# Starting counts of the store and logits semaphores in the router phase, and the waits that use them

A Trainium2 kernel in raw Bass, reviewed for correctness before it was run.

## The reference

~~~python
import numpy as np
import jax
import jax.numpy as jnp
def _softmax(x, axis=-1):
    return jax.nn.softmax(x, axis=axis)
def _gelu(x):
    return jax.nn.gelu(x, approximate=True)
def _silu(x):
    return jax.nn.silu(x)
def _sigmoid(x):
    return jax.nn.sigmoid(x)
def _layernorm(x, axis=-1, eps=1e-05):
    m = jnp.mean(x, axis=axis, keepdims=True)
    v = jnp.var(x, axis=axis, keepdims=True)
    return (x - m) / jnp.sqrt(v + eps)
def _scatter_add(tgt, idx, src, axis=0):
    return tgt.at[idx].add(src)
def _segment_sum(src, seg, n):
    return jax.ops.segment_sum(src, seg, n)
kernel_name = 'mk_flamingo_gated_d2_seqx_r8_864242'
def setup_inputs(seed: int=0):
    np.random.seed(seed)
    _w = jnp.asarray
    def _rec_inputs():
        import jax
        import jax.numpy as jnp
        _rk = jax.random.key(seed)
        x = 7.22e-05 + 1 * jax.random.normal(jax.random.fold_in(_rk, 1), (8, 256, 256), jnp.float32)
        _lenS = 256 - jax.random.randint(jax.random.fold_in(_rk, 7), (8,), 0, max(1, 256 // 4) + 1, jnp.int32)
        _lenS2 = 64 - jax.random.randint(jax.random.fold_in(_rk, 8), (8,), 0, max(1, 64 // 4) + 1, jnp.int32)
        _ctx_2048P = jax.random.normal(jax.random.fold_in(_rk, 11), (8, 16, 256), jnp.float32)
        _ctx_2048c = jax.random.dirichlet(jax.random.fold_in(_rk, 511), 0.3 * jnp.ones((16,), jnp.float32), (8, 64))
        _ctx_2048t = jnp.einsum('bsk,bkd->bsd', _ctx_2048c, _ctx_2048P)
        _ctx_2048t = _ctx_2048t * jax.lax.rsqrt(jnp.mean(jnp.square(_ctx_2048t)) + 1e-12) * 0.953939
        ctx_2048 = -0.000514642 + 1.00011 * (_ctx_2048t + 0.3 * jax.random.normal(jax.random.fold_in(_rk, 611), (8, 64, 256), jnp.float32))
        _validS = jnp.arange(256)[None, :] < _lenS[:, None]
        _validS2 = jnp.arange(64)[None, :] < _lenS2[:, None]
        _causal = jnp.tril(jnp.ones((256, 256), dtype=bool))
        mask_BxS2_bk0 = jnp.logical_not(jnp.broadcast_to(_validS2[:, :], (8, 64)))
        _g = jax.random.normal(jax.random.fold_in(_rk, 9001), (2, 2), jnp.float32)
        _g = jnp.sign(_g) * jnp.maximum(jnp.abs(_g), 1.0) + (_g == 0) * 1.0
        g_xattn = _g[0]
        g_ffn = _g[1]
        return (x, ctx_2048, mask_BxS2_bk0, g_xattn, g_ffn)
    x, ctx_2048, mask_BxS2_bk0, g_xattn, g_ffn = _rec_inputs()
    def _L0_xattn_setup():
        import jax, jax.numpy as jnp
        import numpy as np
        D_MODEL = 256
        NUM_HEADS = 16
        HEAD_DIM = D_MODEL // NUM_HEADS
        def _fq_sym(x, axis):
            s = jnp.max(jnp.abs(x), axis=axis, keepdims=True) / 127.0
            s = jnp.maximum(s, 1e-08)
            q = jnp.clip(jnp.round(x / s), -127.0, 127.0) * s
            return x + jax.lax.stop_gradient(q - x)
        def _fq_unsigned(x, axis):
            s = jnp.max(x, axis=axis, keepdims=True) / 255.0
            s = jnp.maximum(s, 1e-08)
            q = jnp.clip(jnp.round(x / s), 0.0, 255.0) * s
            return x + jax.lax.stop_gradient(q - x)
        key = jax.random.key(seed)
        ks = jax.random.split(key, 8)
        B, N, M, C = (2, 256, 64, D_MODEL)
        return {'x': jax.random.normal(ks[0], (B, N, C), jnp.float32), 'cond': jax.random.normal(ks[1], (B, M, C), jnp.float32), 'Wq': jax.random.normal(ks[2], (C, C), jnp.float32) * 0.02, 'bq': jnp.zeros((C,), jnp.float32), 'Wkv': jax.random.normal(ks[3], (C, 2 * C), jnp.float32) * 0.02, 'bkv': jnp.zeros((2 * C,), jnp.float32), 'Wp': jax.random.normal(ks[4], (C, C), jnp.float32) * 0.02, 'bp': jnp.zeros((C,), jnp.float32)}
    _L0_xattn_all = _L0_xattn_setup()
    _L0_xattn_in = {k: v for k, v in _L0_xattn_all.items() if k in ('Wq', 'bq', 'Wkv', 'bkv', 'Wp', 'bp')}
    del _L0_xattn_all
    def _L0_ffn_setup():
        import jax, jax.numpy as jnp
        import numpy as np
        EPS = 1e-05
        def _quant_weight(w):
            scale = jnp.mean(jnp.abs(w)) + EPS
            wq = jnp.clip(jnp.round(w / scale), -1.0, 1.0) * scale
            return w + jax.lax.stop_gradient(wq - w)
        def _quant_act(x):
            scale = jnp.maximum(jnp.max(jnp.abs(x), axis=-1, keepdims=True), EPS) / 127.0
            xq = jnp.clip(jnp.round(x / scale), -128.0, 127.0) * scale
            return x + jax.lax.stop_gradient(xq - x)
        def bitlinear(x, w):
            return jnp.einsum('bsi,oi->bso', _quant_act(x), _quant_weight(w))
        key = jax.random.key(seed)
        k1, k2, k3, k4 = jax.random.split(key, 4)
        d_model, d_ff = (256, 1024)
        B, S = (4, 256)
        x = jax.random.normal(k1, (B, S, d_model), dtype=jnp.float32)
        w_gate = jax.random.normal(k2, (d_ff, d_model), dtype=jnp.float32) * 0.02
        w_up = jax.random.normal(k3, (d_ff, d_model), dtype=jnp.float32) * 0.02
        w_down = jax.random.normal(k4, (d_model, d_ff), dtype=jnp.float32) * 0.02
        return {'x': x, 'w_gate': w_gate, 'w_up': w_up, 'w_down': w_down}
    _L0_ffn_all = _L0_ffn_setup()
    _L0_ffn_in = {k: v for k, v in _L0_ffn_all.items() if k in ('w_gate', 'w_up', 'w_down')}
    del _L0_ffn_all
    def _L1_xattn_setup():
        import jax, jax.numpy as jnp
        import numpy as np
        key = jax.random.key(seed)
        k1, k2, k3 = jax.random.split(key, 3)
        B, S, D, M = (8, 256, 256, 128)
        hidden_states = jax.random.normal(k1, (B, S, D), dtype=jnp.float32)
        memory_tokens = jax.random.normal(k2, (B, M, D), dtype=jnp.float32)
        memory_mask = jax.random.randint(k3, (B, M), 0, 2).astype(jnp.bool_)
        return {'hidden_states': hidden_states, 'memory_tokens': memory_tokens, 'memory_mask': memory_mask}
    _L1_xattn_all = _L1_xattn_setup()
    _L1_xattn_in = {k: v for k, v in _L1_xattn_all.items() if k in ()}
    del _L1_xattn_all
    def _L1_ffn_setup():
        import jax, jax.numpy as jnp
        import numpy as np
        D_MODEL = 256
        MLP_RATIO = 4
        TOP_K = 2
        N_EXPERTS = 8
        D_INT = D_MODEL * MLP_RATIO // TOP_K
        BATCH, SEQ = (2, 512)
        key = jax.random.key(seed)
        kx, kr, ki, ko = jax.random.split(key, 4)
        x = jax.random.normal(kx, (BATCH, SEQ, D_MODEL), dtype=jnp.float32)
        Wr = jax.random.normal(kr, (N_EXPERTS, D_MODEL), dtype=jnp.float32) * 0.02
        Win = jax.random.normal(ki, (N_EXPERTS, D_INT, D_MODEL), dtype=jnp.float32) * 0.02
        Wout = jax.random.normal(ko, (N_EXPERTS, D_MODEL, D_INT), dtype=jnp.float32) * 0.02
        return {'x': x, 'Wr': Wr, 'Win': Win, 'Wout': Wout}
    _L1_ffn_all = _L1_ffn_setup()
    _L1_ffn_in = {k: v for k, v in _L1_ffn_all.items() if k in ('Wr', 'Win', 'Wout')}
    del _L1_ffn_all
    return {'x': x, 'ctx_2048': ctx_2048, 'mask_BxS2_bk0': mask_BxS2_bk0, 'g_xattn': g_xattn, 'g_ffn': g_ffn, 'L0_xattn_Wq': _L0_xattn_in['Wq'], 'L0_xattn_bq': _L0_xattn_in['bq'], 'L0_xattn_Wkv': _L0_xattn_in['Wkv'], 'L0_xattn_bkv': _L0_xattn_in['bkv'], 'L0_xattn_Wp': _L0_xattn_in['Wp'], 'L0_xattn_bp': _L0_xattn_in['bp'], 'L0_ffn_w_gate': _L0_ffn_in['w_gate'], 'L0_ffn_w_up': _L0_ffn_in['w_up'], 'L0_ffn_w_down': _L0_ffn_in['w_down'], 'L1_ffn_Wr': _L1_ffn_in['Wr'], 'L1_ffn_Win': _L1_ffn_in['Win'], 'L1_ffn_Wout': _L1_ffn_in['Wout']}
def reference(x, ctx_2048, mask_BxS2_bk0, g_xattn, g_ffn, L0_xattn_Wq, L0_xattn_bq, L0_xattn_Wkv, L0_xattn_bkv, L0_xattn_Wp, L0_xattn_bp, L0_ffn_w_gate, L0_ffn_w_up, L0_ffn_w_down, L1_ffn_Wr, L1_ffn_Win, L1_ffn_Wout):
    import jax
    import jax.numpy as jnp
    def _L0_xattn_ref(x, cond, Wq, bq, Wkv, bkv, Wp, bp):
        import jax, jax.numpy as jnp
        import numpy as np
        D_MODEL = 256
        NUM_HEADS = 16
        HEAD_DIM = D_MODEL // NUM_HEADS
        def _fq_sym(x, axis):
            s = jnp.max(jnp.abs(x), axis=axis, keepdims=True) / 127.0
            s = jnp.maximum(s, 1e-08)
            q = jnp.clip(jnp.round(x / s), -127.0, 127.0) * s
            return x + jax.lax.stop_gradient(q - x)
        def _fq_unsigned(x, axis):
            s = jnp.max(x, axis=axis, keepdims=True) / 255.0
            s = jnp.maximum(s, 1e-08)
            q = jnp.clip(jnp.round(x / s), 0.0, 255.0) * s
            return x + jax.lax.stop_gradient(q - x)
        B, N, C = x.shape
        H, hd = (NUM_HEADS, HEAD_DIM)
        q = (x @ Wq + bq).reshape(1, B * N, H, hd)
        kv = (cond @ Wkv + bkv).reshape(1, -1, 2, H, hd)
        k, v = (kv[:, :, 0], kv[:, :, 1])
        scale = 1.0 / np.sqrt(hd).astype(np.float32)
        q = jnp.transpose(q * scale, (0, 2, 1, 3))
        k = jnp.transpose(k, (0, 2, 1, 3))
        v = jnp.transpose(v, (0, 2, 1, 3))
        q = _fq_sym(q, axis=-1)
        k = _fq_sym(k, axis=-1)
        v = _fq_sym(v, axis=2)
        attn = jnp.einsum('bhqd,bhkd->bhqk', q, k)
        attn = jax.nn.softmax(attn.astype(jnp.float32), axis=-1)
        attn = _fq_unsigned(attn, axis=-1)
        out = jnp.einsum('bhqk,bhkd->bhqd', attn, v)
        out = jnp.transpose(out, (0, 2, 1, 3)).reshape(B, N, C)
        return out @ Wp + bp
    def _L0_ffn_ref(x, w_gate, w_up, w_down):
        import jax, jax.numpy as jnp
        import numpy as np
        EPS = 1e-05
        def _quant_weight(w):
            scale = jnp.mean(jnp.abs(w)) + EPS
            wq = jnp.clip(jnp.round(w / scale), -1.0, 1.0) * scale
            return w + jax.lax.stop_gradient(wq - w)
        def _quant_act(x):
            scale = jnp.maximum(jnp.max(jnp.abs(x), axis=-1, keepdims=True), EPS) / 127.0
            xq = jnp.clip(jnp.round(x / scale), -128.0, 127.0) * scale
            return x + jax.lax.stop_gradient(xq - x)
        def bitlinear(x, w):
            return jnp.einsum('bsi,oi->bso', _quant_act(x), _quant_weight(w))
        gate = jax.nn.sigmoid(bitlinear(x, w_gate))
        up = bitlinear(x, w_up)
        h = gate * up
        return bitlinear(h, w_down)
    def _L1_xattn_ref(hidden_states, memory_tokens, memory_mask):
        import jax, jax.numpy as jnp
        import numpy as np
        B, S, D = hidden_states.shape
        scale = 1.0 / jnp.sqrt(jnp.asarray(D, hidden_states.dtype))
        scores = jnp.einsum('bsd,bmd->bsm', hidden_states, memory_tokens) * scale
        neg_inf = jnp.asarray(-1e+30, scores.dtype)
        scores = jnp.where(memory_mask[:, None, :], scores, neg_inf)
        attn = jax.nn.softmax(scores, axis=-1)
        readout = jnp.einsum('bsm,bmd->bsd', attn, memory_tokens)
        valid_b = jnp.any(memory_mask, axis=-1)
        out = jnp.where(valid_b[:, None, None], readout, jnp.zeros_like(readout))
        return out
    def _L1_ffn_ref(x, Wr, Win, Wout):
        import jax, jax.numpy as jnp
        import numpy as np
        D_MODEL = 256
        MLP_RATIO = 4
        TOP_K = 2
        N_EXPERTS = 8
        D_INT = D_MODEL * MLP_RATIO // TOP_K
        BATCH, SEQ = (2, 512)
        orig_shape = x.shape
        xf = x.reshape(-1, orig_shape[-1])
        T = xf.shape[0]
        logits = xf @ Wr.T
        scores, expert = jax.lax.top_k(logits, TOP_K)
        weights = jax.nn.softmax(scores, axis=-1)
        gate = jnp.zeros((T, N_EXPERTS), dtype=xf.dtype)
        gate = gate.at[jnp.arange(T)[:, None], expert].add(weights)
        y = jnp.zeros_like(xf)
        for e in range(N_EXPERTS):
            h = jax.nn.silu(xf @ Win[e].T)
            y = y + gate[:, e:e + 1] * (h @ Wout[e].T)
        return y.reshape(orig_shape)
    x = x + jnp.tanh(g_xattn[0]) * _L0_xattn_ref(_layernorm(x, axis=-1), ctx_2048, L0_xattn_Wq, L0_xattn_bq, L0_xattn_Wkv, L0_xattn_bkv, L0_xattn_Wp, L0_xattn_bp)
    x = x + jnp.tanh(g_ffn[0]) * _L0_ffn_ref(_layernorm(x, axis=-1), L0_ffn_w_gate, L0_ffn_w_up, L0_ffn_w_down)
    x = x + jnp.tanh(g_xattn[1]) * _L1_xattn_ref(_layernorm(x, axis=-1), ctx_2048, mask_BxS2_bk0)
    x = x + jnp.tanh(g_ffn[1]) * _L1_ffn_ref(_layernorm(x, axis=-1), L1_ffn_Wr, L1_ffn_Win, L1_ffn_Wout)
    return x
_drawn_inputs = setup_inputs
def setup_inputs(seed=0):
    import zlib
    import numpy as np
    out = dict(_drawn_inputs(seed))
    spreads = {'g_ffn': (-1.0, 0.6),
     'L0_xattn_bq': (0.0, 0.8),
     'L0_xattn_bkv': (0.0, 0.352),
     'L0_xattn_bp': (0.0, 0.1)}
    factors = {'L0_xattn_Wq': 8.0, 'L0_xattn_Wkv': 5.062, 'L0_ffn_w_gate': 27.199}
    for name, (base, spread) in spreads.items():
        noise = np.random.default_rng([zlib.crc32(name.encode()), seed]).standard_normal(out[name].shape)
        drawn = base * np.exp(spread * noise) if base else spread * noise
        out[name] = jnp.asarray(drawn.astype(out[name].dtype))
    for name, factor in factors.items():
        out[name] = (out[name] * factor).astype(out[name].dtype)
    return out
~~~

## The kernel before

This version passed the check below.

Parts that the change does not touch are left out, as marked.

~~~python
import concourse.bass as bass
from concourse import mybir
ReduceOp = bass.bass_isa.ReduceOp
from contextlib import ExitStack
F32 = mybir.dt.float32
BF16 = mybir.dt.bfloat16
I16 = mybir.dt.int16
U8 = mybir.dt.uint8
U32 = mybir.dt.uint32
I32 = mybir.dt.int32
ALU = mybir.AluOpType
ACT = mybir.ActivationFunctionType
AX = mybir.AxisListType
P = 128
TOKENS, C = 2048, 256
NT = TOKENS // P
CC = C // P
KEYS = 512
KB = KEYS // P
H, HD = 16, 16
BATCH, M = 8, 64
FF = 1024
E, DI = 8, 512
TOPK = 2
SLOTS = (TOPK * TOKENS + E * (P - 1)) // P
SPLIT = 8
MAGIC = 12582912.0
LN255 = 5.541263545158426
LN_EPS = 1e-5
Q_EPS = 1e-8
F_EPS = 1e-5
NEG = 1e30
ACT_PAIRS = (1, 3, 5, 7)
DVE_PAIRS = tuple(j for j in range(8) if j not in ACT_PAIRS)
def flamingo_kernel(nc, x_d, ctx_d, ctxT_d, mask_d, gx_d, gf_d, wq_d, bq_d, wkv_d, bkv_d, wp_d, bp_d,
                    wg_d, wu_d, wd_d, wr_d, win_d, wout_d, out_d):
    xn_d = nc.dram_tensor("normalised", (TOKENS, C), F32).ap()
    stack = ExitStack()
    with stack:
        def sb(name, shape, dt=F32):
            return stack.enter_context(nc.sbuf_tensor(name, shape, dt))
        def pb(name, shape, dt=F32):
            return stack.enter_context(nc.psum_tensor(name, shape, dt))
        def sem(name):
            return stack.enter_context(nc.semaphore(name))
# ... lines 46 to 61 left out
        WIN, WOUT = big[:, 0:E * CC * DI], big[:, E * CC * DI:]
        KC = big[:, 0:4096].bitcast(BF16).rearrange("p (k h d) -> p k h d", k=KB, h=H)
        KT = big[:, 4096:8192].bitcast(BF16).rearrange("p (h k) -> p h k", h=H)
        wf = [big[:, 8192 + i * CC * FF:8192 + (i + 1) * CC * FF] for i in range(3)]
        R = big[:, 14336:16384].bitcast(I16).rearrange("p (a b c) -> p a b c", a=4, b=2)
# ... lines 67 to 79 left out
        V = sb("V", [P, KB, C], BF16)
# ... lines 81 to 97 left out
        QC = sb("QC", [P, H, SPLIT * HD], BF16)
        QT = sb("QT", [P, H, P], BF16)
        junk = ktmp[:, :, :].rearrange("p k c -> p (k c)").bitcast(BF16).rearrange("p (a k) -> p a k", a=4)
        ebias = sb("ebias", [P, H])
        PT = sb("PT", [P, 4, 2 * KB * P], BF16)
# ... lines 103 to 182 left out
        S = pb("S", [P, 4, 512])
        T = pb("T", [P, 2, 512])
        PV = pb("PV", [P, 512])
        QB = pb("QB", [P, 512])
        names = """x_in w_in1 w_in2 w_in3 consts iota_r gate_r
# ... lines 188 to 192 left out
            c_xh c_xhT c_xT c_sc c_sm c_mx c_ex c_rc c_f c_pT c_pTe c_rd c_x c_bs c_mask
            rt_xh rt_T rt_xT rt_lg rt_lgs rt_top rt_topi rt_sel rt rt_gap rt_exp rt_const rt_picks rt_order
            rt_store rt_hit rt_mm rt_slots
            w_exp ex_in0 ex_in1 ex_from ex_turn ex_xT ex_h ex_act ex_hT ex_hTe ex_y ex_yo ex_add out_init
            apart apart_d rstd_r2 kct_in kevD""".split()
# ... lines 198 to 207 left out
            return a[:, j:j + 1] if isinstance(j, int) else a[:, bass.ds(j, 1)]
        def back(t, j):
            return (t, j) if j >= 0 else (t - 1, j + 8)
        Tb = T[:, :, :].rearrange("p a b -> p (a b)").bitcast(BF16).rearrange("p (a b) -> p a b", a=2)
        Ti = T[:, :, :].rearrange("p a b -> p (a b)").bitcast(I16).rearrange("p (a b) -> p a b", a=2)
        QBb = QB[:, :].bitcast(BF16)
        Sb = S[:, :, :].rearrange("p a b -> p (a b)").bitcast(BF16).rearrange("p (a b) -> p a b", a=4)
        Rb = R[:, :, :, :].rearrange("p a b c -> p (a b c)").bitcast(BF16).rearrange("p (a b c) -> p a b c", a=4, b=2)
        @block.sync
        def _(eng):
            eng.dma_start(ctxT[:, :, :], ctxT_d.rearrange("(a p) k -> p a k", p=P)).then_inc(s["w_in1"], 16)
            eng.dma_start(wkv[:, :, :], wkv_d.rearrange("(a p) k -> p a k", p=P)).then_inc(s["w_in1"], 16)
            eng.dma_start(bkv[:, :], bkv_d.partition_broadcast(P)).then_inc(s["w_in1"], 16)
            for a in range(4):
                eng.dma_start(x[:, 4 * a:4 * a + 4, :],
                              x_d.rearrange("(t p) c -> p t c", p=P)[:, 4 * a:4 * a + 4, :]).then_inc(s["x_in"], 16)
            eng.dma_start(wq[:, :, :], wq_d.rearrange("(a p) k -> p a k", p=P)).then_inc(s["w_in2"], 16)
            eng.dma_start(bq[:, :], bq_d.partition_broadcast(P)).then_inc(s["w_in2"], 16)
            eng.dma_start(graw[:, 0:2], gx_d.partition_broadcast(P)).then_inc(s["w_in2"], 16)
            eng.dma_start(graw[:, 2:4], gf_d.partition_broadcast(P)).then_inc(s["w_in2"], 16)
            eng.dma_start(wp[:, :, :], wp_d.rearrange("(a p) k -> p a k", p=P)).then_inc(s["w_in2"], 16)
            eng.dma_start(bp[:, :], bp_d.partition_broadcast(P)).then_inc(s["w_in2"], 16)
            eng.dma_start(wf[0][:, :].rearrange("p (a k) -> p a k", a=CC),
                          wg_d.rearrange("(a p) k -> p a k", p=P)).then_inc(s["w_in3"], 16)
            eng.dma_start(wf[1][:, :].rearrange("p (a k) -> p a k", a=CC),
                          wu_d.rearrange("(a p) k -> p a k", p=P)).then_inc(s["w_in3"], 16)
            eng.dma_start(wf[2][:, :].rearrange("p (a k) -> p a k", a=FF // P),
                          wd_d.rearrange("(a p) k -> p a k", p=P)).then_inc(s["w_in3"], 16)
            eng.dma_start(ctxn[:, :, :], ctx_d.rearrange("(b m) c -> m b c", m=M)).then_inc(s["w_in3"], 16)
            eng.dma_start(wr[:, :, :], wr_d.rearrange("(a p) k -> p a k", p=P)).then_inc(s["w_in3"], 16)
            eng.dma_start(maskb[:, :], mask_d.partition_broadcast(P)).then_inc(s["w_in3"], 16)
            eng.wait_ge(s["x1_r"], NT)
            for e in range(E):
                eng.dma_start(WIN[:, e * CC * DI:(e + 1) * CC * DI].rearrange("p (a k) -> p a k", a=CC),
                              win_d[e].rearrange("(a p) k -> p a k", p=P)).then_inc(s["w_exp"], 16)
            eng.wait_ge(s["wpool"], 9)
            for e in range(E):
                eng.dma_start(WOUT[:, e * CC * DI:(e + 1) * CC * DI].rearrange("p (a k) -> p a k", a=DI // P),
                              wout_d[e].rearrange("(a p) k -> p a k", p=P)).then_inc(s["w_exp"], 16)
            for a in range(4):
                eng.wait_ge(s["c_x"], 4 * a + 4)
                eng.dma_start(out_d[512 * a:512 * a + 512, :].rearrange("(t p) c -> p t c", p=P),
                              x[:, 4 * a:4 * a + 4, :]).then_inc(s["out_init"], 16)
            eng.dma_start(out_d[TOKENS:TOKENS + P, :], x[:, 0, :]).then_inc(s["out_init"], 16)
            with eng.Fori(0, NT // 4) as g:
                eng.wait_ge(s["rt_xh"], g * 4 + 4)
                eng.dma_start(xn_d[bass.ds(g * 512, 512), :].rearrange("(t p) c -> p t c", p=P),
                              xr).then_inc(s["rt_store"], 16)
            eng.wait_ge(s["ex_add"], 16 * SLOTS)
        @block.gpsimd
        def _(eng):
            eng.memset(ident[:, :], 0.0).then_inc(s["iota_r"], 1)
            eng.memset(identb[:, :], 0.0).then_inc(s["iota_r"], 1)
            eng.wait_ge(s["iota_r"], 2)
            for m in (ident, identb):
                eng.affine_select(out=m[:, :], in_=m[:, :], compare_op=ALU.not_equal, fill=1.0, base=0,
                                  pattern=[[-1, P]], channel_multiplier=1).then_inc(s["consts"], 1)
            eng.iota(iota[:, :], [[1, P]], 0, 0, allow_small_or_imprecise_dtypes=True).then_inc(s["rt_const"], 1)
            eng.iota(token1[:, :], [[P, NT]], 1, 1, allow_small_or_imprecise_dtypes=True).then_inc(s["rt_const"], 1)
            eng.iota(padrow[:, :], [[0, 1]], TOKENS + 1, 1, allow_small_or_imprecise_dtypes=True).then_inc(s["rt_const"], 1)
            eng.memset(onesb[:, :], 1.0).then_inc(s["rt_const"], 1)
            eng.memset(trib[:, :], 1.0).then_inc(s["rt_const"], 1)
            eng.memset(lower[:, :, :], 1.0).then_inc(s["rt_const"], 1)
            eng.memset(picks[:, NT, :], 0.0).then_inc(s["rt_const"], 1)
            eng.memset(zeros[:, :], 0.0).then_inc(s["rt_const"], 1)
            eng.wait_ge(s["rt_const"], 8)
            eng.affine_select(out=trib[:, :], in_=trib[:, :], compare_op=ALU.is_gt, fill=0.0, base=0,
                              pattern=[[1, P]], channel_multiplier=-1).then_inc(s["rt_const"], 1)
            eng.affine_select(out=lower[:, :, :], in_=lower[:, :, :], compare_op=ALU.is_gt, fill=0.0, base=0,
                              pattern=[[1, E], [-1, E]], channel_multiplier=0).then_inc(s["rt_const"], 1)
            eng.wait_ge(s["vred"], 2)
            eng.partition_all_reduce(vmaxb[:, :], vmax[:, :], P, ReduceOp.max).then_inc(s["vall"], 1)
            eng.wait_ge(s["wabs_r"], 3)
            eng.partition_all_reduce(wabs_all[:, :], wabs[:, :], P, ReduceOp.add).then_inc(s["wall"], 1)
            def apart(which, value):
                eng.wait_ge(which, value)
                eng.sem_inc(s["apart"], 1)
            def q_prep(u):
                v3 = lambda a: a[:, :].rearrange("p (h d) -> p h d", h=H)
                slots = QC[:, :, :].rearrange("p h (s d) -> p h s d", s=SPLIT)
                n = [0]
                def step(ins):
                    n[0] += 1
                    ins.then_inc(s["qprep"], 1)
                    apart(s["qprep"], 9 * u + n[0])
                if not (isinstance(u, int) and u == 0):
                    eng.wait_ge(s["qB_r"], u)
                eng.wait_ge(s["qi_r"], u + 1)
                step(eng.tensor_tensor(v3(qy), v3(q), qinv[:, :].unsqueeze(2).to_broadcast([P, H, HD]), ALU.mult))
# ... lines 297 to 310 left out
                add_bias(t)
                q_prep(t + 1)
            add_bias(NT - 1)
            eng.wait_ge(s["wsc"], 3)
            for i in range(3):
                eng.tensor_scalar(wf[i][:, :], wf[i][:, :], winv[:, i:i + 1], MAGIC, ALU.mult, ALU.add).then_inc(s["wpool"], 1)
                eng.wait_ge(s["wpool"], 3 * i + 1)
                eng.tensor_scalar(wf[i][:, :], wf[i][:, :], -MAGIC, 1.0, ALU.add, ALU.mult).then_inc(s["wpool"], 1)
                eng.wait_ge(s["wpool"], 3 * i + 2)
                eng.tensor_scalar(wi[i][:, :], wf[i][:, :], 1.0, -1.0, ALU.min, ALU.max).then_inc(s["wpool"], 1)
            def round_h(t):
                apart(s["f_hf"], t + 1)
                eng.tensor_scalar(hq[:, :], hid[:, :], hf[:, 0:1], MAGIC, ALU.mult, ALU.add).then_inc(s["f_hq"], 1)
                if not (isinstance(t, int) and t == 0):
                    apart(s["f_hiT"], t)
                apart(s["f_hq"], 2 * t + 1)
                eng.tensor_scalar(hi[:, :], hq[:, :], -MAGIC, 1.0, ALU.add, ALU.mult).then_inc(s["f_hq"], 1)
            def rx(u):
                apart(s["f_inv"], u + 1)
                eng.tensor_scalar(xq[:, :], xh[:, :], finv[:, 0:1], MAGIC, ALU.mult, ALU.add).then_inc(s["f_rq"], 1)
                if not (isinstance(u, int) and u == 0):
                    apart(s["f_xiT"], u)
                apart(s["f_rq"], 2 * u + 1)
                eng.tensor_scalar(xi[:, :], xq[:, :], -MAGIC, 1.0, ALU.add, ALU.mult).then_inc(s["f_rq"], 1)
            rx(0)
            rx(1)
            round_h(0)
            with eng.Fori(1, NT - 1) as t:
                rx(t + 1)
                round_h(t)
            round_h(NT - 1)
            def gather(j, b=None):
                b = j % 2 if b is None else b
                if not (isinstance(j, int) and j < 2):
                    eng.wait_ge(s["ex_turn"], j - 1)
                apart(s["ex_from"], j + 1)
                eng.indirect_dma_start(xg[:, b, :], None, xn_d[:, :],
                                       bass.IndirectOffsetOnAxis(ap=rows_in[:, b:b + 1], axis=0)).then_inc(s[f"ex_in{b}"], 16)
            def scatter(j, b):
                if not (isinstance(j, int) and j < 1):
                    eng.wait_ge(s["ex_add"], j * 16)
                apart(s["ex_yo"], 2 * j + 2)
                eng.indirect_dma_start(out_d[:, :], bass.IndirectOffsetOnAxis(ap=rows_out[:, b:b + 1], axis=0),
                                       yo[:, b, :], None, compute_op=ALU.add).then_inc(s["ex_add"], 16)
            eng.wait_ge(s["rt_store"], 16 * (NT // 4))
            gather(0)
            gather(1)
            eng.wait_ge(s["out_init"], 80)
            for j in range(3):
                gather(j + 2)
                scatter(j, j % 2)
            with eng.Fori(0, (SLOTS - 5) // 2) as u:
                for i in range(2):
                    gather(u * 2 + (i + 5), 1 - i)
                    scatter(u * 2 + (i + 3), 1 - i)
            scatter(SLOTS - 2, 1)
            scatter(SLOTS - 1, 0)
        @block.scalar
        def _(eng):
            eng.wait_ge(s["w_in3"], 96)
            eng.wait_ge(s["w_in2"], 96)
            eng.activation(gates[:, :], graw[:, :], ACT.Tanh).then_inc(s["gate_r"], 1)
            for i in range(3):
                eng.activation(KC[:, i, :, :].rearrange("p h d -> p (h d)"), wf[i][:, :], ACT.Abs,
                               accum_out=wabs[:, i:i + 1]).then_inc(s["wabs_r"], 1)
            def ln_sqrt(n):
                eng.wait_ge(s["lns"], 3 * n + 1)
                eng.activation(lnt[:, 1, :], lnt[:, 0, :], ACT.Sqrt).then_inc(s["lna"], 1)
            def normalise(out, t):
                return eng.activation(out, x[:, t, :], ACT.Identity, bias=nbias[:, t:t + 1] if isinstance(t, int) else nbias[:, bass.ds(t, 1)],
                                      scale=rstd[:, t:t + 1] if isinstance(t, int) else rstd[:, bass.ds(t, 1)])
            ln_sqrt(0)
            for i in range(8):
                if i % 2:
                    eng.wait_ge(s["kct"], i + 1)
                    eng.activation(KT[:, 8 * (i % 2):8 * (i % 2) + 8, P * (i // 2):P * (i // 2) + P],
                                   Tb[:, i % 2, :].rearrange("p (a b) -> p a b", a=8), ACT.Copy).then_inc(s["kev"], 1)
            def q_norm(u):
                if isinstance(u, int) and u == 0:
                    eng.wait_ge(s["rstd_r"], 2)
                else:
                    eng.wait_ge(s["xhT_r"], u)
                normalise(xh[:, :], u).then_inc(s["xh_r"], 1)
            def q_xT(u):
                eng.wait_ge(s["xhT_r"], u + 1)
                eng.activation(xT[:, :], QB[:, 0:C], ACT.Copy).then_inc(s["xT_r"], 1)
            def body(t, main, prev, nxt):
                first = not prev
                if nxt:
# ... lines 400 to 438 left out
            def f_sig(t):
                for k in range(2):
                    eng.wait_ge(s["f_gu"], 2 * t + (k + 1))
                    eng.wait_ge(s["f_fg"], 2 * t + 1)
                    if not (isinstance(t, int) and t == 0):
                        eng.wait_ge(s["f_h"], 2 * t + (k - 1))
                    eng.activation(sig[:, k, :], S[:, 2 * k, :], ACT.Sigmoid, scale=fg[:, 0:1]).then_inc(s["f_sig"], 1)
            def f_hiT(t):
                eng.wait_ge(s["f_hiT"], t + 1)
                eng.activation(hiT[:, :], Tb[:, 1, :], ACT.Copy).then_inc(s["f_hiTe"], 1)
            f_stage1(0)
            f_xiT(0)
            f_stage1(1)
            f_sig(0)
            f_xiT(1)
            f_hiT(0)
            with eng.Fori(1, NT - 1) as t:
                f_stage1(t + 1)
                f_sig(t)
                f_xiT(t + 1)
                f_hiT(t)
            f_sig(NT - 1)
            f_hiT(NT - 1)
            ln_sqrt(2)
            eng.wait_ge(s["rstd_r"], 6)
            with eng.Fori(0, BATCH) as b:
                for i in range(2):
                    eng.activation(xh2[:, i, :], x[:, b * 2 + i, :], ACT.Identity, bias=nbias[:, bass.ds(b * 2 + i, 1)],
                                   scale=rstd[:, bass.ds(b * 2 + i, 1)]).then_inc(s["c_xh"], 1)
                for i in range(2):
                    eng.wait_ge(s["c_xhT"], b * 2 + (i + 1))
                    eng.activation(xT2[:, i, :], S[:, i, 0:C], ACT.Copy).then_inc(s["c_xT"], 1)
                for i in range(2):
                    eng.wait_ge(s["c_mx"], b * 2 + (i + 1))
                    eng.activation(pe_[:, i, :], sm[:, i, :], ACT.Exp, bias=smax[:, i:i + 1],
                                   accum_out=ssum[:, i:i + 1]).then_inc(s["c_ex"], 1)
                for i in range(2):
                    eng.wait_ge(s["c_pT"], b * 2 + (i + 1))
                    eng.activation(pT[:, i, :], T[0:M, i, 0:P], ACT.Copy).then_inc(s["c_pTe"], 1)
                for i in range(2):
                    eng.wait_ge(s["c_x"], b * 2 + (i + 1))
            ln_sqrt(3)
            eng.wait_ge(s["rstd_r"], 8)
            with eng.Fori(0, NT // 4) as g:
                eng.wait_ge(s["rt_store"], g * 16)
                for i in range(4):
                    eng.activation(xr[:, i, :], x[:, g * 4 + i, :], ACT.Identity, bias=nbias[:, bass.ds(g * 4 + i, 1)],
                                   scale=rstd[:, bass.ds(g * 4 + i, 1)]).then_inc(s["rt_xh"], 1)
                for i in range(4):
                    eng.wait_ge(s["rt_T"], g * 4 + (i + 1))
                    eng.activation(xrT[:, i, :], S[:, i, 0:C], ACT.Copy).then_inc(s["rt_xT"], 1)
                eng.wait_ge(s["rt_lg"], g * 4 + 4)
            eng.wait_ge(s["rt_gap"], 1)
            eng.activation(gw[:, 1, :], gw[:, 0, :], ACT.Exp).then_inc(s["rt_exp"], 1)
            def turned_x(j, b):
                eng.wait_ge(s["ex_turn"], j + 1)
                after(eng, s["ex_h"], j - 1)
                eng.activation(xgT[:, b, :], T[:, b, 0:C], ACT.Copy).then_inc(s["ex_xT"], 1)
            def silu(j, b):
                eng.wait_ge(s["ex_h"], j + 1)
                after(eng, s["ex_hT"], j - 1)
                eng.activation(hact[:, b, :], S[:, b, :], ACT.Silu).then_inc(s["ex_act"], 1)
            turned_x(0, 0)
            for j in range(2):
                silu(j, j % 2)
                turned_x(j + 1, (j + 1) % 2)
            with eng.Fori(0, (SLOTS - 3) // 2) as u:
                for i in range(2):
                    silu(u * 2 + (i + 2), i)
                    turned_x(u * 2 + (i + 3), 1 - i)
            silu(SLOTS - 1, 0)
        @block.vector
        def _(eng):
            def layer_norm_scales(n):
                for t in range(NT):
                    last = eng.bn_aggr(mv[:, t, :], st[:, t, :])
                    last.then_inc(s["aggr"], 1)
                eng.wait_ge(s["aggr"], NT * (n + 1))
                eng.tensor_scalar(lnt[:, 0, :], mv[:, :, 1], LN_EPS, None, ALU.add).then_inc(s["lns"], 1)
                eng.wait_ge(s["lna"], n + 1)
                eng.reciprocal(lnt[:, 2, :], lnt[:, 1, :]).then_inc(s["lns"], 1)
                eng.wait_ge(s["lns"], 3 * n + 2)
                eng.tensor_tensor(lnt[:, 3, :], lnt[:, 2, :], lnt[:, 2, :], ALU.mult).then_inc(s["lns"], 1)
                eng.wait_ge(s["lns"], 3 * n + 3)
                eng.tensor_tensor(lnt[:, 1, :], lnt[:, 3, :], lnt[:, 0, :], ALU.mult).then_inc(s["rstd_r2"], 1)
                eng.wait_ge(s["rstd_r2"], 2 * n + 1)
                eng.tensor_scalar(lnt[:, 3, :], lnt[:, 1, :], -0.5, 1.5, ALU.mult, ALU.add).then_inc(s["rstd_r2"], 1)
                eng.wait_ge(s["rstd_r2"], 2 * n + 2)
                eng.tensor_tensor(rstd[:, :], lnt[:, 2, :], lnt[:, 3, :], ALU.mult).then_inc(s["rstd_r"], 1)
# ... lines 528 to 539 left out
            link(eng.tensor_reduce(vmax[:, :], kv[:, :, C:].rearrange("p k c -> p c k"), AX.X, ALU.max, apply_absolute_value=True))
            eng.sem_inc(s["vred"], 2)
            k4 = kv[:, :, 0:C].rearrange("p k (h d) -> p k h d", h=H)
            t4 = ktmp[:, :, :].rearrange("p k (h d) -> p k h d", h=H)
# ... lines 544 to 556 left out
            for part in range(3):
# ... lines 558 to 560 left out
                if part < 2:
                    link(eng.tensor_tensor(tf, tf, parts[:, :, part, :], ALU.subtract))
            eng.sem_inc(s["kct_in"], 1)
            eng.wait_ge(s["vall"], 1)
            link(eng.tensor_scalar(vscale[:, :], vmaxb[:, :], 1.0 / 127.0, Q_EPS, ALU.mult, ALU.max))
            eng.sem_inc(s["vq"], 1)
            link(eng.reciprocal(vinv[:, :], vscale[:, :]))
            link(eng.tensor_tensor(ktmp[:, :, :], kv[:, :, C:], vinv[:, :].unsqueeze(1).to_broadcast([P, KB, C]), ALU.mult))
            link(eng.tensor_scalar(V[:, :, :].rearrange("p k c -> p (k c)"), flat, MAGIC, -MAGIC, ALU.add, ALU.add))
            eng.sem_inc(s["vq"], 1)
            link(eng.tensor_scalar(wscale[:, :], wabs_all[:, :], 1.0 / (C * FF), F_EPS, ALU.mult, ALU.add))
            eng.reciprocal(winv[:, :], wscale[:, :]).then_inc(s["wsc"], 1)
# ... lines 573 to 694 left out
                eng.scalar_tensor_tensor(out=x[:, t, :], in0=PV[:, 0:C], scalar=ho[:, 0:1], in1=x[:, t, :],
                                         op0=ALU.mult, op1=ALU.add).then_inc(s["f_x"], 1)
                eng.wait_ge(s["f_x"], t + 1)
                eng.bn_stats(st[:, t, :], x[:, t, :]).then_inc(s["f_bs"], 1)
            f_scale(0)
            f_scales2(0)
            f_scale(1)
            f_hidden(0)
            f_scales2(1)
            with eng.Fori(1, NT - 1) as t:
                f_scale(t + 1)
                f_out(t - 1)
                f_hidden(t)
                f_scales2(t + 1)
            f_out(NT - 2)
            f_hidden(NT - 1)
            f_out(NT - 1)
            eng.wait_ge(s["f_bs"], NT)
            layer_norm_scales(2)
            eng.wait_ge(s["c_mask"], 1)
            with eng.Fori(0, BATCH) as b:
                for i in range(2):
                    eng.wait_ge(s["c_sc"], b * 2 + (i + 1))
                    eng.scalar_tensor_tensor(out=sm[:, i, :], in0=S[:, 2 + i, 0:M], scalar=1.0 / 16.0,
                                             in1=madd[:, bass.ds(b * M, M)], op0=ALU.mult, op1=ALU.add).then_inc(s["c_sm"], 1)
                for i in range(2):
                    eng.wait_ge(s["c_sm"], b * 2 + (i + 1))
                    eng.tensor_reduce(smax[:, i:i + 1], sm[:, i, :], AX.X, ALU.max, negate=True).then_inc(s["c_mx"], 1)
                for i in range(2):
                    eng.wait_ge(s["c_ex"], b * 2 + (i + 1))
                    eng.reciprocal(srec[:, i:i + 1], ssum[:, i:i + 1]).then_inc(s["c_rc"], 1)
                for i in range(2):
                    eng.wait_ge(s["c_rc"], b * 2 + (i + 1))
                    eng.tensor_scalar(sfac[:, i:i + 1], srec[:, i:i + 1], gvalid[:, bass.ds(b, 1)], None, ALU.mult).then_inc(s["c_f"], 1)
                for i in range(2):
                    eng.wait_ge(s["c_rd"], b * 2 + (i + 1))
                    eng.wait_ge(s["c_f"], b * 2 + (i + 1))
                    eng.scalar_tensor_tensor(out=x[:, b * 2 + i, :], in0=(PV, QB)[i][:, 0:C], scalar=sfac[:, i:i + 1],
                                             in1=x[:, b * 2 + i, :], op0=ALU.mult, op1=ALU.add).then_inc(s["c_x"], 1)
                for i in range(2):
                    eng.wait_ge(s["c_x"], b * 2 + (i + 1))
                    eng.bn_stats(st[:, b * 2 + i, :], x[:, b * 2 + i, :]).then_inc(s["c_bs"], 1)
            eng.wait_ge(s["c_bs"], NT)
            layer_norm_scales(3)
            with eng.Fori(0, NT // 4) as g:
                eng.wait_ge(s["rt_lg"], g * 4 + 4)
                eng.tensor_copy(lg[:, :, :], PV[:, 0:4 * E].rearrange("p (i e) -> p i e", i=4)).then_inc(s["rt_lgs"], 1)
                for i in range(4):
                    if i == 0:
                        eng.wait_ge(s["rt_lgs"], g + 1)
                        eng.sem_inc(s["apart_d"], 1)
                    eng.max(top[:, i, :], lg[:, i, :]).then_inc(s["rt_top"], 1)
                for i in range(4):
                    eng.wait_ge(s["rt_top"], g * 4 + (i + 1))
                    eng.sem_inc(s["apart_d"], 1)
                    eng.max_index(topi[:, i, :], top[:, i, :], lg[:, i, :]).then_inc(s["rt_topi"], 1)
                eng.tensor_copy(topv[:, bass.ds(g * 4, 4), :], top[:, :, 0:TOPK]).then_inc(s["rt_sel"], 1)
                eng.wait_ge(s["rt_topi"], g * 4 + 4)
                eng.tensor_copy(topx[:, bass.ds(g * 4, 4), :], topi[:, :, 0:TOPK]).then_inc(s["rt_sel"], 1)
                eng.wait_ge(s["rt_sel"], g * 2 + 2)
            n = [0]
            def step(ins):
                n[0] += 1
                ins.then_inc(s["rt"], 1)
                eng.wait_ge(s["rt"], n[0])
            eng.tensor_tensor(gw[:, 0, :], topv[:, :, 1], topv[:, :, 0], ALU.subtract).then_inc(s["rt_gap"], 1)
            eng.wait_ge(s["rt_const"], 10)
            step(eng.tensor_tensor(pick[:, :, :, :], iota[:, 0:E].unsqueeze(1).unsqueeze(1).to_broadcast([P, TOPK, NT, E]),
                                   topx[:, :, :].rearrange("p t k -> p k t").unsqueeze(3).to_broadcast([P, TOPK, NT, E]), ALU.is_equal))
            eng.tensor_tensor(picks[:, 0:NT, :], pick[:, 0, :, :], pick[:, 1, :, :], ALU.add).then_inc(s["rt_picks"], 1)
            eng.wait_ge(s["rt_exp"], 1)
            step(eng.tensor_scalar(gw[:, 0, :], gw[:, 1, :], 1.0, None, ALU.add))
            step(eng.reciprocal(gw[:, 2, :], gw[:, 0, :]))
            step(eng.tensor_scalar(gk[:, 0, :], gw[:, 2, :], gates[:, 3:4], None, ALU.mult))
            step(eng.tensor_tensor(gk[:, 1, :], gk[:, 0, :], gw[:, 1, :], ALU.mult))
            eng.wait_ge(s["rt_order"], 1)
            pos = PV[:, 0:NT * E].rearrange("p (t e) -> p t e", t=NT)
            step(eng.tensor_scalar(cnt[:, :], PV[:, NT * E:(NT + 1) * E], (P - 1) / 2.0, 1.0 / P, ALU.add, ALU.mult))
            step(eng.tensor_scalar(tiles_of[:, :], cnt[:, :], MAGIC, -MAGIC, ALU.add, ALU.add))
            step(eng.tensor_tensor(lowprod[:, :, :], lower[:, :, :], tiles_of[:, :].unsqueeze(1).to_broadcast([P, E, E]), ALU.mult))
            step(eng.tensor_reduce(base[:, :], lowprod[:, :, :], AX.X, ALU.add))
            step(eng.tensor_tensor(upto[:, :], base[:, :], tiles_of[:, :], ALU.add))
            step(eng.tensor_scalar(order[:, :, :], pos, -(P - 1) / 2.0, 1.0 / P, ALU.add, ALU.mult))
            step(eng.tensor_scalar(block_[:, :, :], order[:, :, :], MAGIC, -MAGIC, ALU.add, ALU.add))
            step(eng.scalar_tensor_tensor(out=row_[:, :, :], in0=block_[:, :, :], scalar=-float(P), in1=pos, op0=ALU.mult, op1=ALU.add))
            step(eng.tensor_tensor(block_[:, :, :], block_[:, :, :], base[:, :].unsqueeze(1).to_broadcast([P, NT, E]), ALU.add))
            for value, chosen in ((row_, tok_row), (block_, tok_tile)):
                step(eng.tensor_tensor(picked[:, :, :, :], pick[:, :, :, :], value[:, :, :].unsqueeze(1).to_broadcast([P, TOPK, NT, E]), ALU.mult))
                step(eng.tensor_reduce(chosen[:, :], picked[:, :, :, :].rearrange("p k t e -> p (k t) e"), AX.X, ALU.add))
            step(eng.tensor_tensor(ended[:, :, :], iota[:, 0:SLOTS].unsqueeze(2).to_broadcast([P, SLOTS, E]),
                                   upto[:, :].unsqueeze(1).to_broadcast([P, SLOTS, E]), ALU.is_ge))
            step(eng.tensor_reduce(tile_e[:, :], ended[:, :, :], AX.X, ALU.add))
            step(eng.tensor_scalar(tile_off[:, :], tile_e[:, :], E - 1.0, float(CC * DI), ALU.min, ALU.mult))
            with eng.Fori(0, NT // 2) as u:
# ... lines 789 to 801 left out
            eng.tensor_tensor(slot_out[:, :], slot[:, 0, :], empty[:, :], ALU.add).then_inc(s["rt_slots"], 1)
            eng.sem_inc(s["rt_slots"], 1)
            def number(j, b, h):
                after(eng, s[f"ex_in{b}"], h * 16)
# ... lines 806 to 835 left out
        def _(eng):
# ... lines 837 to 965 left out
                for k in range(8):
                    mm = eng.matmul(PV[:, 0:C], hiT[:, k * P:k * P + P], wi[2][:, k * C:k * C + C], start=k == 0, stop=k == 7)
                mm.then_inc(s["f_dn"], 1)
            eng.wait_ge(s["wpool"], 9)
            f_turn_x(0)
            f_gate_up(0)
            f_turn_x(1)
            f_down(0)
            with eng.Fori(1, NT - 1) as t:
                f_gate_up(t)
                f_down2(t - 1)
                f_turn_x(t + 1)
                f_down(t)
            f_gate_up(NT - 1)
            f_down2(NT - 2)
            f_down(NT - 1)
            f_down2(NT - 1)
            eng.wait_ge(s["f_x"], NT)
            with eng.Fori(0, BATCH) as b:
                for i in range(2):
                    eng.wait_ge(s["c_xh"], b * 2 + (i + 1))
                    for a in range(CC):
                        mm = eng.transpose(S[:, i, a * P:a * P + P], xh2[:, i, a * P:a * P + P], ident[:, :])
                    mm.then_inc(s["c_xhT"], 1)
                for i in range(2):
                    eng.wait_ge(s["c_xT"], b * 2 + (i + 1))
                    for a in range(CC):
                        mm = eng.matmul(S[:, 2 + i, 0:M], xT2[:, i, a * P:a * P + P], ctxT[:, a, bass.ds(b * M, M)],
                                        start=a == 0, stop=a == CC - 1)
                    mm.then_inc(s["c_sc"], 1)
                for i in range(2):
                    eng.wait_ge(s["consts"], 2)
                    eng.wait_ge(s["c_ex"], b * 2 + (i + 1))
                    eng.transpose(T[0:M, i, 0:P], pe_[:, i, :], ident[:, :]).then_inc(s["c_pT"], 1)
                for i in range(2):
                    eng.wait_ge(s["consts"], 2)
                    eng.wait_ge(s["c_pTe"], b * 2 + (i + 1))
                    eng.matmul((PV, QB)[i][:, 0:C], pT[:, i, :], ctxn[:, b, :], start=True, stop=True).then_inc(s["c_rd"], 1)
            with eng.Fori(0, NT // 4) as g:
                for i in range(4):
                    eng.wait_ge(s["rt_xh"], g * 4 + (i + 1))
                    for a in range(CC):
                        mm = eng.transpose(S[:, i, a * P:a * P + P], xr[:, i, a * P:a * P + P], ident[:, :])
                    mm.then_inc(s["rt_T"], 1)
                eng.wait_ge(s["rt_lgs"], g)
                for i in range(4):
                    eng.wait_ge(s["rt_xT"], g * 4 + (i + 1))
                    for a in range(CC):
                        mm = eng.matmul(PV[:, i * E:i * E + E], xrT[:, i, a * P:a * P + P], wr[:, a, :], start=a == 0, stop=a == CC - 1)
                    mm.then_inc(s["rt_lg"], 1)
            eng.wait_ge(s["rt_picks"], 1)
            eng.matmul(PV[:, 0:(NT + 1) * E], trib[:, :], picks[:, :, :].rearrange("p t e -> p (t e)"), start=True, stop=False)
            for t in range(NT):
                mm = eng.matmul(PV[:, (t + 1) * E:(NT + 1) * E], onesb[:, :],
                                picks[:, t:t + 1, :].to_broadcast([P, NT - t, E]), start=False, stop=t == NT - 1)
            mm.then_inc(s["rt_order"], 1)
            eng.sem_inc(s["rt_mm"], 4)
            eng.matmul(QB[:, 0:2 * SLOTS], ident[:, :], zeros[:, :], start=True, stop=False)
            with eng.Fori(0, NT // 2) as u:
                for i in range(4):
                    eng.wait_ge(s["rt_hit"], u * 12 + (3 * i + 3))
                    eng.matmul(QB[:, 0:2 * SLOTS], hitr[:, i, :], hitt[:, i, :, :].rearrange("p a j -> p (a j)"),
                               start=False, stop=False).then_inc(s["rt_mm"], 1)
            eng.matmul(QB[:, 0:2 * SLOTS], ident[:, :], zeros[:, :], start=False, stop=True).then_inc(s["rt_mm"], 1)
            def turn_x(j, b, h):
                eng.wait_ge(s[f"ex_in{b}"], 16 * h + 16)
                after(eng, s["ex_xT"], j - 1)
                for a in range(CC):
                    mm = eng.transpose(T[:, b, a * P:a * P + P], xg[:, b, a * P:a * P + P], ident[:, :])
                mm.then_inc(s["ex_turn"], 1)
            def first(j, b, off):
                eng.wait_ge(s["ex_xT"], j + 1)
                after(eng, s["ex_act"], j - 1)
                for a in range(CC):
                    mm = eng.matmul(S[:, b, :], xgT[:, b, a * P:a * P + P], WIN[:, bass.ds(off + a * DI, DI)], start=a == 0, stop=a == CC - 1)
                mm.then_inc(s["ex_h"], 1)
            def turn_h(j, b):
                eng.wait_ge(s["ex_act"], j + 1)
                after(eng, s["ex_hTe"], j - 1)
                for a in range(DI // P):
                    mm = eng.transpose(S[:, 2 + b, a * P:a * P + P], hact[:, b, a * P:a * P + P], ident[:, :])
                mm.then_inc(s["ex_hT"], 1)
            def second(j, b, off):
                eng.wait_ge(s["ex_hTe"], j + 1)
                after(eng, s["ex_yo"], 2 * (j - 1))
                for a in range(DI // P):
                    mm = eng.matmul((PV, QB)[b][:, 0:C], hactT[:, b, a * P:a * P + P], WOUT[:, bass.ds(off + a * C, C)],
                                    start=a == 0, stop=a == DI // P - 1)
                mm.then_inc(s["ex_y"], 1)
# ... lines 1055 to 1081 left out
def kernel(**inputs):
# ... lines 1083 to 1100 left out
    for name, v in laid.items():
        v = _np.ascontiguousarray(v)
        arrays[f"in_{name}_dram"] = v
        args.append(nc.dram_tensor(f"in_{name}_dram", v.shape, _mybir.dt.from_np(v.dtype), kind="ExternalInput").ap())
    args.append(nc.dram_tensor("out_dram", (TOKENS + P, C), F32, kind="ExternalOutput").ap())
# ... lines 1106 to 1109 left out
~~~

## The change

The router phase normalises four token tiles per trip, stores them to `xn_d`, and computes expert logits into `PV`. Two of its semaphores, `rt_store` and `rt_lgs`, were waited on with a value of zero in the first trip. The change primes each with one increment from its own producer: 16 from the sync engine and 1 from the vector engine. Every wait on them is raised by the same amount, so each trip, the first included, waits on a real event.

~~~diff
--- before.py
+++ after.py
@@ -248,8 +248,9 @@
                 eng.wait_ge(s["c_x"], 4 * a + 4)
                 eng.dma_start(out_d[512 * a:512 * a + 512, :].rearrange("(t p) c -> p t c", p=P),
                               x[:, 4 * a:4 * a + 4, :]).then_inc(s["out_init"], 16)
             eng.dma_start(out_d[TOKENS:TOKENS + P, :], x[:, 0, :]).then_inc(s["out_init"], 16)
+            eng.sem_inc(s["rt_store"], 16)
             with eng.Fori(0, NT // 4) as g:
                 eng.wait_ge(s["rt_xh"], g * 4 + 4)
                 eng.dma_start(xn_d[bass.ds(g * 512, 512), :].rearrange("(t p) c -> p t c", p=P),
                               xr).then_inc(s["rt_store"], 16)
@@ -351,9 +352,9 @@
                     eng.wait_ge(s["ex_add"], j * 16)
                 apart(s["ex_yo"], 2 * j + 2)
                 eng.indirect_dma_start(out_d[:, :], bass.IndirectOffsetOnAxis(ap=rows_out[:, b:b + 1], axis=0),
                                        yo[:, b, :], None, compute_op=ALU.add).then_inc(s["ex_add"], 16)
-            eng.wait_ge(s["rt_store"], 16 * (NT // 4))
+            eng.wait_ge(s["rt_store"], 16 * (NT // 4) + 16)
             gather(0)
             gather(1)
             eng.wait_ge(s["out_init"], 80)
             for j in range(3):
@@ -479,9 +480,9 @@
                     eng.wait_ge(s["c_x"], b * 2 + (i + 1))
             ln_sqrt(3)
             eng.wait_ge(s["rstd_r"], 8)
             with eng.Fori(0, NT // 4) as g:
-                eng.wait_ge(s["rt_store"], g * 16)
+                eng.wait_ge(s["rt_store"], g * 16 + 16)
                 for i in range(4):
                     eng.activation(xr[:, i, :], x[:, g * 4 + i, :], ACT.Identity, bias=nbias[:, bass.ds(g * 4 + i, 1)],
                                    scale=rstd[:, bass.ds(g * 4 + i, 1)]).then_inc(s["rt_xh"], 1)
                 for i in range(4):
@@ -735,14 +736,15 @@
                     eng.wait_ge(s["c_x"], b * 2 + (i + 1))
                     eng.bn_stats(st[:, b * 2 + i, :], x[:, b * 2 + i, :]).then_inc(s["c_bs"], 1)
             eng.wait_ge(s["c_bs"], NT)
             layer_norm_scales(3)
+            eng.sem_inc(s["rt_lgs"], 1)
             with eng.Fori(0, NT // 4) as g:
                 eng.wait_ge(s["rt_lg"], g * 4 + 4)
                 eng.tensor_copy(lg[:, :, :], PV[:, 0:4 * E].rearrange("p (i e) -> p i e", i=4)).then_inc(s["rt_lgs"], 1)
                 for i in range(4):
                     if i == 0:
-                        eng.wait_ge(s["rt_lgs"], g + 1)
+                        eng.wait_ge(s["rt_lgs"], g + 2)
                         eng.sem_inc(s["apart_d"], 1)
                     eng.max(top[:, i, :], lg[:, i, :]).then_inc(s["rt_top"], 1)
                 for i in range(4):
                     eng.wait_ge(s["rt_top"], g * 4 + (i + 1))
@@ -1006,9 +1008,9 @@
                     eng.wait_ge(s["rt_xh"], g * 4 + (i + 1))
                     for a in range(CC):
                         mm = eng.transpose(S[:, i, a * P:a * P + P], xr[:, i, a * P:a * P + P], ident[:, :])
                     mm.then_inc(s["rt_T"], 1)
-                eng.wait_ge(s["rt_lgs"], g)
+                eng.wait_ge(s["rt_lgs"], g + 1)
                 for i in range(4):
                     eng.wait_ge(s["rt_xT"], g * 4 + (i + 1))
                     for a in range(CC):
                         mm = eng.matmul(PV[:, i * E:i * E + E], xrT[:, i, a * P:a * P + P], wr[:, a, :], start=a == 0, stop=a == CC - 1)
~~~

## The check

The check is the build for the chip, then a run in the instruction-level simulator with its race detector on. The run must end, and the outputs must be finite and agree with the reference within bounds. The ways it can end:

A. it passes
B. a data race: two accesses to the same memory (SBUF, PSUM or DRAM) that nothing orders, a PSUM bank conflict among them
C. a semaphore race: a wait that different increments can meet, or an increment or clear that is not ordered with a wait and can change what the wait sees
D. deadlock or hang: instructions wait on each other for ever, whether the build finds the cycle, the simulator stops, or the run times out
E. NaN or inf turns up in an output or on the way
F. wrong values: finite, but they differ from the reference by more than the check allows
G. a read of memory that was never written or still holds another tile's data, or an access out of bounds
H. the build refuses the kernel: no space, an operand or instruction that the hardware rules do not allow, or a check of the builder such as low-precision accumulation
I. the chip stops the program with an error

## The review, before the run

The change touches only two counters, so the questions are the counts, the order of mixed increments, and new cycles.

**`rt_store`, counts.** The sync engine adds 16 once with `eng.sem_inc(s["rt_store"], 16)`. Each of the NT // 4 = 4 stores then adds 16, so the values are 16, 32, 48, 64, 80.
- The scalar engine waits for `g * 16 + 16`, which is 16, 32, 48, 64. On trip g that means the prime plus stores 0 to g-1, exactly the stores that must finish before `xr` is rewritten.
- GpSimd waits for `16 * (NT // 4) + 16` = 80, the full total, before the first gather from `xn_d`. The old bound of 64 would now have let it start one store early; it was raised too.

**`rt_store`, order of increments.** This semaphore now takes increments from a sequencer and from DMAs, so it deserves the least trust. The Trainium skill's DMA page advises a dedicated semaphore that is zero at its first DMA use, and this one stands at 16.

The hazard would be partial DMA increments completing a count on behalf of something else. Store 0 waits for `rt_xh` >= 4. That comes from scalar activations which run only after the scalar engine has seen 16, and only the prime can have supplied it.

Store g+1 likewise needs activations that ran after the wait for store g. At most one store is in flight, so no wait can be met by two different sets of increments. What is left is a builder or detector rule against mixing the two sources. No such rule is visible.

**`rt_lgs`, counts.** The vector engine adds 1 after `layer_norm_scales(3)`, then 1 per `tensor_copy`, giving 1 to 5.
- PE waits for `g + 1`: the prime on trip 0, then copy g-1 of `PV` before its matmuls overwrite `PV`.
- The vector engine waits for `g + 2`, the prime plus its own copy g, before `eng.max` reads `lg`.

Copy g waits for `rt_lg` >= 4g+4, which PE raises after its own wait, so increment and wait alternate strictly. The prime follows an unwaited `nbias` write, but nobody uses it to guard that write. The scalar engine reads `rstd` and `nbias` after `rstd_r` >= 8.

**Cycles.** The sync engine reaches its prime after `x1_r`, `wpool` >= 9 and `c_x` up to 16. None of these depends on the router phase. The scalar engine has already seen `c_x` reach 16 at the end of its cross-attention loop, and ran `ln_sqrt(3)` before the new wait.

The vector prime needs `lna` from that same `ln_sqrt(3)`, which comes before the scalar engine's `rt_store` wait. PE has issued its trip-0 transposes before waiting for `rt_lgs` >= 1. The vector loop waits for `rt_lg` only after the prime. No edge points back.

**Data.** `PV` at router trip 0: PE waits for `rt_xh`, which follows the scalar wait for all `c_x`, so the vector reads of `PV` and `QB` are finished. The scalar engine rewrites `xr` only after the store wait and `rt_lg`, which covers the PE transposes. `out_init` is unchanged and still waited for at 80. The extra edges only remove overlap.

**Build.** `sem_inc` with values above 1 is already used, for example `eng.sem_inc(s["rt_mm"], 4)`, which primes a counter in the same way. The wait expressions have forms used elsewhere in loops.

**Other users.** No other shown line waits on either semaphore. A hidden wait left at its old value would be one step too weak. PE's later write to `PV` is guarded by `rt_picks`, and the gathers by the raised wait, so no other wait seems needed.

**Numerics.** No shape, dtype or arithmetic changes.

Chances: A 88, B 2, C 4, D 2, E 0, F 1, G 0, H 3, I 0.

Forecast: A.

## The result

The version passed the check.

## Which parts matter

Each of these was run through the same check:

- the change without its part at lines 355 to 355 (from `eng.wait_ge(s["rt_store"], 16 * (NT // 4))`) of the kernel before: failed with a data race ("RaceCondition: Single-core race (core 0) / READ(normalised) without proper synchronization with prior op WRITE(normalised) that updates s_rt_store to 80, but this READ only waited on s_rt_store >= 64. Both are SDMA packets (numbered per (queue, engine) ring, over the whole run, in the order their producers registered them): prior is packets on HWDGE queue of SP (qSPDynamicHW) engines 0,1,2,3,4,5,6,7,8,9,10,11,12,13,14,15 (#43 on engine 0); current is packet #2 on SWDGE queue 0 (qPoolDynamic) engine 14: different DMA queues, and nothing but a waited semap")
- the change without its part at lines 483 to 483 (from `eng.wait_ge(s["rt_store"], g * 16)`) of the kernel before: failed with a data race ("RaceCondition: Single-core race (core 0) / WRITE(sig) without proper synchronization with prior op READ(sig) that updates s_rt_store to 32, but this WRITE only waited on s_rt_store >= 16. The prior op is SDMA packets on HWDGE queue of SP (qSPDynamicHW) engines 0,1,2,3,4,5,6,7,8,9,10,11,12,13,14,15 (#40 on engine 0). / Prior Instruction I-115 :  SP DMACopy out=[dt.float32@normalised_set:R[SP_tmp_113][[256, 128], [32768, 4], [1, 256]], R64[SP_bcreg1_lo:SP_bcreg1_hi]] in=[dt.float32@sig_set:[[1024, 128], [256, 4], [1, 256]], R64[SP_bcreg1_lo:SP_bcreg1_hi]] ")
- the change without its part at lines 744 to 744 (from `eng.wait_ge(s["rt_lgs"], g + 1)`) of the kernel before: failed with a data race ("RaceCondition: Single-core race (core 0) / READ(lg) without proper synchronization with prior op WRITE(lg) which is DVE instruction #965, but this READ is only synchronized with DVE instructions through #964. / Prior Instruction I-1778 : DVE TensorCopy wait:S[s_rt_lg]>=R[DVE_tmp_1775] out=[dt.float32@lg_set:[[32, 128], [1, 32]]] in=[dt.float32@PV_set:[[512, 128], [1, 32]]]  update:S[s_rt_lgs]++1")

## Why

The change holds because each counter is primed once, by the engine that also issues its later increments, and every shown wait on it rises by the same amount. The sync engine adds 16 with `eng.sem_inc(s["rt_store"], 16)`. The vector engine adds 1 with `eng.sem_inc(s["rt_lgs"], 1)`.

**Stores against the gathers.** The prime and the `NT // 4` = 4 stores take `rt_store` through 16, 32, 48, 64 and 80. The gathers read `xn_d` after `eng.wait_ge(s["rt_store"], 16 * (NT // 4) + 16)`, which is 80, so all four stores have landed. With the wait left at 64, the prime plus three stores meet it. That run failed on READ(normalised) against a store that "updates s_rt_store to 80, but this READ only waited on s_rt_store >= 64".

**Stores against the rewrite of `xr`.** The new scalar waits are 16, 32, 48 and 64 for g = 0 to 3: the prime plus the stores of all earlier trips. The old waits give 0, 16, 32 and 48. At g = 1 the value 16 is met by the prime alone, while the store of g = 0 brings the counter to 32.

The run with this wait left alone reports exactly those two numbers: a READ that updates the counter to 32 and a WRITE that waited for 16. The tool names the buffer `sig`, and its source pattern of four tiles of 256 fits the store of `xr`. The line that defines `xr` is left out.

**`lg` on the vector engine.** The copy into `lg` raises `rt_lgs`, and `eng.max` reads `lg` after `eng.wait_ge(s["rt_lgs"], g + 2)`: the prime and copies 0 to g. With `g + 1`, the prime and the earlier copies meet the wait, so the copy just issued is not covered. That run failed with READ(lg) synchronised only through #964 while the write is #965.

Program order on one engine does not replace this wait. The Trainium skill's VectorE page on DVE perf modes says that the drain between instructions does not make a same-engine read-after-write safe.

**`PV` between PE and vector.** PE now waits for `g + 1`, the prime and copies 0 to g-1, before its matmuls overwrite `PV`. With the old `g`, the copy of the previous trip would not be covered, and no other shown line orders it before those matmuls. This was not run.

**The primes themselves.** In code order, the scalar engine waits for `rt_store` before its activations, and the sync engine waits for `rt_xh` before its store. Without the prime, scalar at g = 0 waits for 16, the store that could supply it waits for four `rt_xh`, and scalar raises those only after its wait. That is a deadlock by reading.

`rt_lgs` has the same shape. PE waits for 1 before its logits matmuls, and vector waits for their `rt_lg` before the copy. Neither removal was run.

**Mixed increments.** Store g+1 needs activations issued after scalar has seen stores 0 to g in full. At most one store is in flight, so no part of a later store can complete an earlier count.

The runs settle three of the four raised waits. They do not isolate the PE wait or either prime.

## On a chip

The Trainium skill's page on DMA says that a DMA semaphore must be 0 at its first DMA use, while `rt_store` now stands at 16 when its first store is issued. The simulator accepted this, and nothing shown tells how a chip run treats it.

## The review in hindsight

The forecast was right. The step that decided it was the listing of values, "16, 32, 48, 64, 80", set against each wait, together with the remark that the old bound of 64 would let GpSimd "start one store early". The run with that part left out failed with those very numbers.

The review also gave the right reason for the `g + 2` wait. It treated the mix of a sequencer increment with DMA increments as the weakest place and ruled out partial increments there by showing that at most one store is in flight.

The review checked for cycles with the primes in place and found none, which the pass bears out. For `rt_store` it noted that only the prime can have supplied the first 16. It did not spell out that, with the raised waits, removing either prime would close a cycle by reading. That is a small omission and did not affect the forecast.

## What to carry to other kernels

When a counter is given a starting value, find every wait on it and raise each by that value: three waits left at their old number each gave a data race here. For a counter that DMAs raise, the page cited under On a chip asks for 0 at the first DMA use; the simulator accepted a starting value here for the sync engine's stores, and nothing shown tells how a chip run treats it. Write out the counter's values per trip and ask which increments can meet each wait; a prime can stand in for the very store or copy that the wait was meant to cover. Include waits of an engine on its own result, since the run with the old `rt_lgs` wait raced within the vector engine.
